# A change to a kernel

A Trainium2 kernel in raw Bass. Each change is traced through the code before it is run; then its result is given, and at the end why.

## The inputs

From the reference program:

~~~python
kernel_name = 'mk_cond_seq_d1_seqx_r2_b22e02'
~~~

The reference program's inputs, by name, type and shape:

~~~text
x: float32 [2, 2048, 576]
cond_1152: float32 [2, 576]
L0_cond_W_qkv: float32 [576, 1728]
L0_cond_b_qkv: float32 [1728]
L0_cond_W_proj: float32 [576, 576]
L0_cond_b_proj: float32 [576]
L0_cond_W_fc1: float32 [576, 2304]
L0_cond_b_fc1: float32 [2304]
L0_cond_W_fc2: float32 [2304, 576]
L0_cond_b_fc2: float32 [576]
L0_cond_W_ada: float32 [576, 3456]
L0_cond_b_ada: float32 [3456]
~~~

## The kernel

This version passes the check below. Parts that the changes do not touch are left out, as marked.

~~~python
from contextlib import ExitStack
import numpy as np
import concourse.bass as bass
from concourse import mybir
F = mybir.dt.float32
R = mybir.dt.float32r
ALU = mybir.AluOpType
ACT = mybir.ActivationFunctionType
AX = mybir.AxisListType
B = 2
L = 2048
C = 576
H = 16
D = 36
# ... lines 15 to 24 left out
VW = D + 1
# ... lines 26 to 28 left out
UQ = 8
# ... lines 30 to 43 left out
class Scope:
    def __init__(self, nc, ctx, tag, top, side="left"):
        self.nc, self.ctx, self.tag, self.top, self.side = nc, ctx, tag, top, side
    def sb(self, name, shape, dt=F):
        return self.ctx.enter_context(self.nc.sbuf_tensor(f"{self.tag}_{name}", shape, dt, side=self.side))
    def ps(self, name, shape):
        return self.ctx.enter_context(self.nc.psum_tensor(f"{self.tag}_{name}", shape, F))
    def sem(self, name):
        return self.top.enter_context(self.nc.semaphore(f"{self.tag}_s_{name}"))
    def sems(self, name, n):
        return [self.sem(f"{name}{i}") for i in range(n)]
# ... lines 55 to 64 left out
class GatedWeights:
    def __init__(self, S, b):
# ... lines 67 to 72 left out
        self.g, self.hi, self.lo, self.z = S.sem(f"wg{b}"), S.sem(f"hi{b}"), S.sem(f"lo{b}"), S.sem(f"wz{b}")
# ... lines 74 to 91 left out
    def high(self, e, kt, stg):
        e.wait_ge(self.g, kt + 1)
        e.activation(self.wh[:, kt, :] if kt < 4 else self.wm[:, :], stg[kt % 2][:, :], ACT.Copy).then_inc(self.hi, 1)
# ... lines 95 to 101 left out
class Prefetch:
    def __init__(self, S, stg, gt, w, ah, al):
# ... lines 104 to 113 left out
        self.oc = [S.sb(f"oc{i}", [VW, 512]) for i in range(2)]
        self.s_o = S.sems("o", 2)
        self.s_who, self.s_sel, self.s_bc, self.s_gb = S.sem("who"), S.sem("sel"), S.sem("bc"), S.sem("gb")
        self.s_a, self.s_x, self.s_xg = S.sems("a", 2), S.sems("x", 2), S.sem("xg")
        self.s_ta, self.s_u, self.s_ah, self.s_al = S.sem("ta"), S.sem("u"), S.sem("ah"), S.sem("al")
        self.s_rz = S.sem("rz")
        self.s_si, self.s_rc, self.s_rh, self.s_rl, self.s_rr = (S.sem("si"), S.sem("rc"), S.sem("rh"), S.sem("rl"),
                                                                 S.sem("rr"))
# ... lines 122 to 128 left out
    def high(self, e, b):
        e.wait_ge(self.s_rc, 1 + 4 * b)
        e.activation(self.rh[:, :], self.si[:, :], ACT.Copy).then_inc(self.s_rh, 1)
# ... lines 132 to 167 left out
class LastBlock:
    def __init__(self, op, oa, ob, oc, s_pv, s_oa, s_oc, s_o):
        self.op, self.oa, self.ob, self.oc = op, oa, ob, oc
        self.s_pv, self.s_oa, self.s_oc, self.s_o = s_pv, s_oa, s_oc, s_o
        self.n = NH * 4
    def evict_odd(self, e):
        e.wait_ge(self.s_pv, 8 * self.n)
        e.wait_ge(self.s_oc, self.n - 2)
        e.activation(self.oa[:, :], self.op[64:64 + VW, :], ACT.Copy).then_inc(self.s_oa, 1)
    def evict_even(self, e):
        e.wait_ge(self.s_pv, 8 * self.n)
        e.wait_ge(self.s_oc, self.n - 2)
        e.tensor_copy(self.ob[:, :], self.op[0:VW, :]).then_inc(self.s_oa, 1)
    def evicted(self, e):
        e.wait_ge(self.s_oa, 2 * self.n)
    def add(self, e):
        self.evicted(e)
        e.wait_ge(self.s_o, 32 * (self.n // 2 - 1))
        e.tensor_tensor(self.oc[:, :], self.oa[:, :], self.ob[:, :], ALU.add).then_inc(self.s_oc, 1)
    def store(self, e, ot, sm):
        e.wait_ge(self.s_oc, self.n)
        e.dma_start(ot[C - D:C, T - 512:T], self.oc[0:D, :]).then_inc(self.s_o, 16)
        e.dma_start(sm[H - 1:H, T - 512:T], self.oc[D:D + 1, :]).then_inc(self.s_o, 16)
class Ahead:
    def __init__(self, S, hh, hl, b1, new, kf):
# ... lines 193 to 200 left out
        self.s_w, self.s_f1, self.s_b1, self.s_hs = S.sems("w", 4), S.sem("f1"), S.sem("b1"), S.sem("hs")
        self.s_whi, self.s_wlo = S.sem("whi"), S.sem("wlo")
# ... lines 203 to 214 left out
class FirstThird:
    def __init__(self, S, w0):
# ... lines 217 to 220 left out
        self.ld, self.hi, self.lo = S.sems("ld", 2), S.sem("hi"), S.sem("lo")
# ... lines 222 to 232 left out
    def high(self, e, kt, stg):
        e.wait_ge(self.ld[kt % 2], (16, 16, 32, 32, 64)[kt])
        e.activation(self.wh[:, kt, :] if kt < 4 else self.wm, stg[kt % 2][:, self.n], ACT.Copy).then_inc(self.hi, 1)
# ... lines 236 to 243 left out
def program(nc, x, cond, W_qkv, b_qkv, W_proj, b_proj, W_fc1, b_fc1, W_fc2, b_fc2, W_ada, b_ada, out):
# ... lines 245 to 250 left out
    vd = dram("vd", [NH, 128, 16 * VW])
# ... lines 252 to 259 left out
    with ExitStack() as top:
# ... lines 261 to 266 left out
        with ExitStack() as late:
            with ExitStack() as both:
                Q = Scope(nc, both, "q", top)
# ... lines 270 to 273 left out
                mx = Q.sb("mx", [128, 16, 4])
# ... lines 275 to 281 left out
                with ExitStack() as ctx:
                    tile = phase_qkv(nc, Scope(nc, ctx, "a", top), ident, adaT, eps, bq, sc, qs0, ks0, qb0, hh0, lo0,
                                     mx, nm, mh, ml, gd, xf, cond, W_ada, b_ada, W_qkv, b_qkv, qkh, qkl, vd)
# ... lines 285 to 295 left out
                with ExitStack() as last:
                    W = Prefetch(Scope(nc, last, "w", top), stg, gt, [w0, w1], ah0, al0)
                    with ExitStack() as ctx:
                        rest = phase_attention(nc, Scope(nc, ctx, "b", top), W, tile, ident, qs0, ks0, qb0, k1, mx, mh, ml,
                                                gd, W_proj, b_proj, xf, qkh, qkl, vd, ot, sm)
                    N = Ahead(Scope(nc, late, "n", top, "right"), [hh0, ah0], [lo0, al0],
                              mx[:, :, :].rearrange("p q k -> p (q k)")[:, 0:FF // 128], new, kf)
# ... lines 303 to 308 left out
def phase_qkv(nc, A, ident, adaT, eps, bq, sc, qs0, ks0, qb0, hh0, lo0, mx, nm, mh, ml, gd, xf, cond, W_ada,
# ... lines 310 to 339 left out
    vx = [A.sb(f"vx{i}", [128, H, 4, VW]) for i in range(2)]
# ... lines 341 to 345 left out
    s_wa, s_bad, s_am, s_row, s_tr, s_ad, s_gd = (A.sem("wa"), A.sem("bad"), A.sem("am"), A.sem("row"), A.sem("tr"),
                                                  A.sem("ad"), A.sem("gd"))
    s_x, s_wq, s_wv = A.sems("x", 2), A.sems("wq", KT), A.sems("wv", KT)
    s_cond, s_ident, s_cz = A.sem("cond"), A.sem("ident"), A.sem("cz")
    s_ct, s_sc, s_am0, s_row0 = A.sem("ct"), A.sem("sc"), A.sem("am0"), A.sem("row0")
    s_vhi, s_vlo, s_qhi, s_qlo = A.sem("vhi"), A.sem("vlo"), A.sem("qhi"), A.sem("qlo")
    s_q0, s_q1, s_s, s_mx = A.sem("q0"), A.sem("q1"), A.sem("s"), A.sem("mx")
    s_nm, s_mt, s_mh, s_m = A.sem("nm"), A.sem("mt"), A.sem("mh"), A.sem("m")
    s_bv, s_bn, s_st, s_sd, s_rs, s_xn = (A.sem("bv"), A.sem("bn"), A.sem("st"), A.sem("sd"), A.sem("rs"),
                                          A.sem("xn"))
    s_tp, s_hf, s_hh, s_lo = A.sem("tp"), A.sem("hf"), A.sem("hh"), A.sem("lo")
    s_mm, s_tf, s_tl, s_vc, s_on = A.sem("mm"), A.sem("tf"), A.sem("tl"), A.sem("vc"), A.sem("on")
# ... lines 358 to 371 left out
    def high(e, kt, cols, stg, s_w, s_hi):
        e.wait_ge(s_w[kt], (2 if cols is QK else 1) * (16 if kt < 4 else 32))
        e.activation(wh[:, kt, cols] if kt < 4 else wm[:, cols], stg[kt], ACT.Copy).then_inc(s_hi, 1)
# ... lines 375 to 394 left out
    def maxima(c, kind, n):
        k = (NF + 4) * (c - HCH - 2) + (n + 4 if kind == "qk" else n)
        return range(k, k + 1) if 0 <= k < 2 * UQ else range(0)
# ... lines 398 to 403 left out
    def sync(e):
# ... lines 405 to 472 left out
        for c in range(NCH):
# ... lines 474 to 477 left out
            for kind, n in steps(c):
                if kind == "qk":
                    vi, p = mod_step(c, n)
                    if vi is not None:
# ... lines 482 to 494 left out
                elif n == 3:
# ... lines 496 to 499 left out
                    e.dma_start(vd[b * H:(b + 1) * H, :, k * 4 * VW:(k + 1) * 4 * VW].rearrange("h p n -> p h n"),
# ... lines 501 to 517 left out
    def tensor(e):
# ... lines 519 to 548 left out
        def score_max(n):
# ... lines 550 to 554 left out
            for a in range(2):
                r = slice(64 * a, 64 * a + D)
                if n:
                    e.wait_ge(s_mx, 2 * n - 1 + a)
                e.matmul(sp[a][:, :], qs0[r, queries], ks0[r, keys], start=True, stop=True).then_inc(s_s, 1)
        def max_rows():
            e.wait_ge(s_nm, 1)
            e.wait_ge(s_mx, 4 * UQ)
# ... lines 563 to 599 left out
        def idle(n):
            for _ in range(n):
# ... lines 602 to 631 left out
        for c in range(NCH):
            h, l = hh[c % 2], lo[c % 2]
            for k, (kind, n) in enumerate(steps(c)):
                if kind == "qk":
                    vi, p = mod_step(c, n)
                    if vi is not None:
# ... lines 638 to 657 left out
    def vector(e):
# ... lines 659 to 744 left out
        for c in range(NCH):
            for k, (kind, n) in enumerate(steps(c)):
                if kind == "qk":
                    vi, p = mod_step(c, n)
                    if vi is not None:
                        modulation(vi, p)
                for m in maxima(c, kind, n):
                    for a in range(2):
                        e.wait_ge(s_s, 2 * m + a + 1)
                        k4 = m % 2 * 2 + a
                        e.tensor_reduce(mx[:, m // 2, k4:k4 + 1], sp[a][:, :], AX.X, ALU.max).then_inc(s_mx, 1)
                if (c, kind, n) == (NCH - 1, "v", 2):
                    e.wait_ge(s_mx, 4 * UQ)
                    e.tensor_reduce(nm[:, :], mx[:, 0:4, :], AX.X, ALU.max, negate=True).then_inc(s_nm, 1)
# ... lines 759 to 786 left out
    def scalar(e):
# ... lines 788 to 798 left out
                    e.wait_ge(s_lo, k - 1)
                if k == 0:
                    e.wait_ge(s_row0, 9)
                if k < 3:
                    e.activation(hh[0][:, kt, :], pt[j][:, :], ACT.Identity, bias=adaT[:, 0, kt, b:b + 1],
                                 scale=adaT[:, 1, kt, b:b + 1]).then_inc(s_hh, 1)
                e.activation(hf[j][:, :], pt[j][:, :], ACT.Identity, bias=adaT[:, 0, kt, b:b + 1],
                             scale=adaT[:, 1, kt, b:b + 1]).then_inc(s_hf, 1)
        e.wait_ge(s_ct, 1)
        e.activation(ex[:, :, :], cT[:, :, :], ACT.Exp, scale=-1.0).then_inc(s_sc, 1)
        def first_modulation():
            e.wait_ge(s_am0, 1)
            e.wait_ge(s_row0, 1)
            for j in range(2):
                e.activation(row0[64:66, j * HALF:(j + 1) * HALF], pm[2 + j][64:66, 0:HALF], ACT.Copy).then_inc(s_row0, 1)
            e.activation(row0[64:66, C:640], pm[3][64:66, HALF - 64:HALF], ACT.Copy).then_inc(s_row0, 1)
        for n in range(5):
            prepare(0, n)
        first_modulation()
        for kt in range(KT):
            high(e, kt, V, sv, s_wv, s_vhi)
            prepare(0, 5 + kt)
        e.wait_ge(s_bv, 32)
        for c in range(NCH):
            for k, (kind, n) in enumerate(steps(c)):
                if c == 0 and kind == "v":
                    for kt in range(n, n + 1 if n < 3 else KT):
                        high(e, kt, QK, sq, s_wq, s_qhi)
                elif (c, kind, n) == (NCH - 1, "v", 0):
                    e.activation(ex[:, 0, :], sc[:, 0, :], ACT.Exp)
                if kind == "qk" and not last(c, kind, n):
                    ft, j, u = c * NF + n, n % 2, c * UN + 8 + n
                    e.wait_ge(s_mm, u + 1)
                    used = tiles_before(ft)
                    if used:
                        e.wait_ge(s_qo[j], 32 * used)
                    e.activation(tf[j][:, :], pm[u % 4][:, :], ACT.Identity, bias=bq[:, n:n + 1])
                    e.activation(th[j][:, :], pm[u % 4][:, :], ACT.Identity, bias=bq[:, n:n + 1]).then_inc(s_tf, 1)
                if c + 1 < NCH:
                    for p in step(c, k):
                        prepare(c + 1, p)
    def gpsimd(e):
        def ones(i):
            e.memset(vx[i][:, :, :, D:D + 1].rearrange("p h t o -> p (h t) o"), 1.0).then_inc(s_on, 1)
        e.memset(ident[:, :], 0.0).then_inc(s_ident, 1)
        e.wait_ge(s_ident, 1)
        e.affine_select(out=ident[:, :], in_=ident[:, :], compare_op=ALU.not_equal, fill=1.0, base=0,
                        pattern=[[-1, 128]], channel_multiplier=1).then_inc(s_ident, 1)
        e.wait_ge(s_ident, 2)
        e.memset(wr[64:128, :].bitcast(F), 0.0).then_inc(s_ident, 1)
        e.wait_ge(s_ident, 3)
        e.wait_ge(s_am0, 1)
        ones(0)
        e.wait_ge(s_qlo, KT)
        ones(1)
        e.wait_ge(s_on, 2)
        e.wait_ge(s_vlo, KT)
        e.memset(ks0[:, LK:L].bitcast(F), 1.0).then_inc(s_on, 1)
    with nc.Block() as block:
        block.sync(sync)
        block.tensor(tensor)
        block.vector(vector)
        block.scalar(scalar)
        block.gpsimd(gpsimd)
    return LastTile(pm[(NCH * UN - 1) % 4][:, :], bq[:, NF - 1:NF], tf[0], th[0], tl[0], NCH * UN, s_mm, s_tf, s_tl, s_qo[0])
def phase_attention(nc, A, W, tile, ident, qs0, ks0, qb0, k1, mx, mh, ml, gd, W_proj, b_proj, xf, qkh, qkl, vd,
                    ot, sm):
    NB = 2
    NP = 8
    G = NH * 32
    NHB = G // 2
    NBLK = G // 8
    W0 = 24
    LAST = NHB // 2 - 8
    INV = NBLK // 2 + 6
    THERE = 2 * UQ
    oa = [A.sb(f"oa{i}", [VW, 512]) for i in range(2)]
    ob = [A.sb(f"ob{i}", [VW, 512]) for i in range(2)]
    nm = [A.sb(f"nm{i}", [128, VW]) for i in range(2)]
    qa, qb = [qs0, A.sb("qa1", [128, L], R)], [qb0, A.sb("qb1", [128, L], R)]
# ... lines 879 to 884 stand in the diff
    ring += [A.ps(f"st{i}", [128, 512]) for i in range(3, 7)]
# ... lines 886 to 891 stand in the diff
    plan, uses = [], []
    def use(kind, n):
        uses.append((kind, n))
        return len(uses) - 1
    todo = THERE
    for hb in range(NHB + 1):
        s = Step()
        s.hb, s.last = hb, None
        s.b = hb // 2 if hb % 2 == 0 else None
        s.late = plan[-1].last if plan else 1
        s.units, s.scores = [], []
        for kind in ("mx", "st", "st", "mx"):
            if kind == "st" and hb < NHB:
                x = 4 * hb + 2 * len(s.scores)
                s.scores.append((x, use("st", x), use("st", x + 1)))
            elif kind == "mx" and todo < 32 * NH:
                m = 2 * (todo - THERE)
                s.units.append((todo, use("mx", m), use("mx", m + 1)))
                todo += 1
                if todo % UQ == 0:
                    s.last = todo // UQ - 1
        s.slot = None if s.late is None else use("mh", s.late)
        s.turn = s.b - LAST - 1 if s.b is not None and LAST < s.b <= LAST + KT else None
        s.turned = None if s.turn is None else use("turn", s.turn)
        s.now = hb - 1 if hb else None
        s.block = (hb - 5) // 4 if hb > 4 and hb % 4 == 1 else None
# ... lines 918 to 930 stand in the diff
                e.wait_ge(W.s_u, n + 1)
    def loaded(e, h):
        if h:
            e.wait_ge(s_qk[h % NB], 256 * (h // NB + h % NB))
    def rows_there(e, p):
        h, u = divmod(p, 4)
        if p:
            e.wait_ge(s_m[h % NB], 64 * (4 * (h // NB) + u + (h % NB)))
    def weight(b):
        j, r = divmod(b - W0, 4) if b is not None else (-1, 0)
        return divmod(j, KT) if 0 <= j < 2 * KT and r == 0 else (None, None)
    def before(s, n):
        return None if s.b is None else s.b - n
    def sync(e):
        def load(h):
            i, b, hd = h % NB, h // H, h % H
            if h == 1:
                e.wait_ge(s_one, 1)
            else:
                e.wait_ge(s_st, 64 * (h - 1))
            if h == H:
                tile.stored(e)
            for rows, q, k in ((rows_a, qa[i], ka[i]), (rows_b, qb[i], kb[i])):
                for dst, r, src, f0, n, t, w in rows(q, k, qkh, qkl, hd * D, C + hd * D, b * L):
                    e.dma_start(dst[r:r + n, :].bitcast(F), src[f0:f0 + n, t:t + w]).then_inc(s_qk[i], 16)
        def load_v(h):
            if h > 1:
                e.wait_ge(s_pv, 32 * (h - 1))
            e.dma_start(vs[h % 2][:, :, :].rearrange("p k d -> p (k d)"), vd[h, :, :]).then_inc(s_v[h % 2], 16)
        def max_rows(p):
            h, u = divmod(p, 4)
            for j, m in enumerate((mh, ml)):
                e.wait_ge(s_mh, 2 * p - 1 + j)
                for r in (ROWS - 2 + j, 64 + ROWS - 2 + j):
                    e.dma_start(qb[h % NB][r:r + 1, u * 512:u * 512 + 512].bitcast(F), m[:, :].bitcast(F)).then_inc(
                        s_m[h % NB], 16)
        load_v(0)
        for b in range(2):
            e.dma_start(W.gt[:, b, :], gd[0, b, :].partition_broadcast(128)).then_inc(W.s_bc, 16)
            e.dma_start(W.gb[:, b, :], b_proj.partition_broadcast(128)).then_inc(W.s_bc, 16)
        tile.store(e, qkh, qkl)
        e.wait_ge(W.s_rz, 1)
        for s in plan:
            i, kt = weight(s.b)
            if i is not None:
                if i == 1 and kt < 2:
                    e.wait_ge(W.w[0].lo, KT)
                W.w[i].load(e, kt, W.stg, W_proj)
            if s.late is not None:
                max_rows(s.late)
            if s.hb < NHB:
                h, r = divmod(s.hb, 16)
                if r == 0 and h + 1 < NH:
                    load(h + 1)
                if r == 4 and h + 1 < NH:
                    load_v(h + 1)
            if s.block is not None:
                h, u = divmod(s.block, 4)
                hd, i = h % H, s.block % 2
                cols = slice((h // H) * L + u * 512, (h // H) * L + u * 512 + 512)
                e.wait_ge(s_oc, s.block + 1)
                e.dma_start(ot[hd * D:hd * D + D, cols], oc[i][0:D, :]).then_inc(s_o[i], 16)
                e.dma_start(sm[hd:hd + 1, cols], oc[i][D:D + 1, :]).then_inc(s_o[i], 16)
                if s.block == INV - 4:
                    for i in range(2):
                        e.wait_ge(s_o[i], 32 * NBLK // 4)
                    W.load_sums(e, 0, sm)
                elif s.block == INV + 4:
                    for c in range(HCH):
                        W.place(e, 0, c)
            if s.b == LAST - 2:
                W.load_tokens(e, 0, W.oi, ot)
            elif s.b == LAST + 1:
                e.wait_ge(W.s_sel, 5)
                W.load_x(e, 0, W.x1, xf)
        for i in range(NB):
            e.wait_ge(s_qk[i], 256 * (NH // NB - 1 + i))
            e.wait_ge(s_m[i], 64 * (4 * NH // NB - 1 + i))
        for i in range(2):
            e.wait_ge(s_v[i], 16 * NH // 2)
        e.wait_ge(W.s_a[0], 48)
        e.wait_ge(W.s_x[0], 16)
        e.wait_ge(W.s_bc, 64)
        e.wait_ge(W.s_si, 64)
        e.wait_ge(W.s_rr, 32 * HCH)
        for w in W.w:
            w.loaded(e)
    def tensor(e):
        def score_max(n, *slots):
            h, k = divmod(n, 32)
            q, c, i = k // 2, k % 2, h % NB
            queries, keys = slice(q * 128, q * 128 + 128), slice(c * 512, c * 512 + 512)
            if k == 0:
                loaded(e, h)
            for a in range(2):
                r = slice(64 * a, 64 * a + D)
                bank_free(e, slots[a])
                e.matmul(bank(slots[a])[:, :], qa[i][r, queries], ka[i][r, keys], start=True, stop=True).then_inc(s_s, 1)
        def max_rows(p, slot):
            e.wait_ge(s_nm, p + 2)
            bank_free(e, slot)
            e.matmul(bank(slot)[0:VW, 0:128], nm[p % 2][:, :], ident[:, :], start=True, stop=True).then_inc(s_mt, 1)
        def scores_t(x, *slots):
            h, p, j = x // 64, x // 16, x % 16 // 2
            i = h % NB
            if j == 0:
                rows_there(e, p)
            keys, queries = slice(j * 128, j * 128 + 128), slice(p % 4 * 512, p % 4 * 512 + 512)
            for a in range(2):
                r = slice(64 * a, 64 * a + 64)
                bank_free(e, slots[a])
                e.matmul(bank(slots[a])[:, :], ka[i][r, keys], qa[i][r, queries], start=True, stop=False)
            for a in range(2):
                r = slice(64 * a, 64 * a + ROWS)
                e.matmul(bank(slots[a])[:, :], kb[i][r, keys], qb[i][r, queries], start=False, stop=True).then_inc(s_st, 1)
        def products(g):
            h, blk, j = g // 32, g // 8, g % 8
            if g % 32 == 0:
                e.wait_ge(s_v[h % 2], 16 * (h // 2 + 1))
            if g == 0:
                e.wait_ge(tile.s_tf, NCH * NF)
            elif j == 0:
                e.wait_ge(s_oa, 2 * blk)
            e.wait_ge(s_p, 2 * g + 2)
            for a in range(2):
                ins = e.matmul(op[64 * a:64 * a + VW, :], vs[h % 2][:, j + 8 * a, :],
                               pt[g % NP][:, a * 512:a * 512 + 512], start=j == 0, stop=j == 7)
            ins.then_inc(s_pv, 1)
        def turn(kt, slot):
            e.wait_ge(W.s_sel, 5)
            e.wait_ge(W.s_rr, 32 * HCH)
            bank_free(e, slot)
            e.matmul(bank(slot)[:, :], W.sel[:, kt, :], W.rr[:, 0, :], start=True, stop=True).then_inc(W.s_ta, 1)
        for s in plan:
            for u in s.units[0:1]:
                score_max(*u)
            for x in s.scores:
# ... lines 1068 to 1093 stand in the diff
            e.tensor_reduce(nm[p % 2][:, 0:4], mx[:, q:q + 4, :], AX.X, ALU.max, negate=True).then_inc(s_nm, 1)
        def max_rows(p, slot):
            e.wait_ge(s_mt, p)
            rows_there(e, p - 1)
            src = bank(slot)[0:4, 0:128]
            e.tensor_copy(mh[:, :], src).then_inc(s_mh, 1)
            e.wait_ge(s_mh, 2 * p - 1)
            e.tensor_tensor(ml[:, :], src, mh[:, :].bitcast(F), ALU.subtract).then_inc(s_mh, 1)
        def select():
            e.memset(W.sel[:, :, :].bitcast(F), 0.0).then_inc(W.s_sel, 1)
            e.wait_ge(W.s_sel, 1)
            e.wait_ge(W.s_who, 3)
            cols, who = W.sel[:, :, :].rearrange("h k c -> h (k c)"), W.x1[0:H, 0, :]
            for r in (0, 64):
                e.tensor_copy(cols[r:r + H, 0:C], who).then_inc(W.s_sel, 1)
                e.tensor_copy(cols[r:r + H, C:640], who[:, 512:C]).then_inc(W.s_sel, 1)
        for t in nm:
            e.memset(t[:, :], 0.0).then_inc(s_nm, 1)
        row_max(1)
        for s in plan:
            if s.block is not None:
                i = s.block % 2
                e.wait_ge(s_pv, 8 * (s.block + 1))
                if s.block > 1:
                    e.wait_ge(s_oc, s.block - 1)
                e.tensor_copy(ob[i][:, :], op[0:VW, :]).then_inc(s_oa, 1)
            if s.hb == 0:
                tile.low(e)
            for u in s.units:
                score_max(*u)
                if u[0] % UQ == UQ - 1:
                    row_max(u[0] // UQ)
            if s.late is not None:
                max_rows(s.late, s.slot)
            if s.block == INV:
                W.invert(e, 0)
            if s.b == LAST:
                select()
            if s.turn is not None:
                e.wait_ge(W.s_ta, s.turn + 1)
                e.wait_ge(W.s_a[0], 48)
# ... lines 1135 to 1140 stand in the diff
            if g >= NP and a == 0:
                e.wait_ge(s_pv, g - NP + 1)
            e.activation(pt[g % NP][:, a * 512:a * 512 + 512], bank(k)[:, :], ACT.Exp, scale=SCALE).then_inc(s_p, 1)
        for s in plan:
            if s.block is not None:
                i = s.block % 2
                e.wait_ge(s_pv, 8 * (s.block + 1))
                if s.block > 1:
                    e.wait_ge(s_oc, s.block - 1)
# ... lines 1150 to 1155 stand in the diff
            if s.block == INV + 1:
                W.high(e, 0)
            i, kt = weight(before(s, 2))
            if i is not None:
                W.w[i].high(e, kt, W.stg)
            if s.turn is not None:
                e.wait_ge(W.s_u, s.turn + 1)
                e.activation(W.ah[:, s.turn, :], W.oi[:, s.turn, :], ACT.Copy).then_inc(W.s_ah, 1)
    def gpsimd(e):
        def low(kt):
            e.wait_ge(W.s_ah, kt + 1)
            if kt == 0:
                e.wait_ge(s_st, 64 * (NH - 1))
            if kt < 4:
                e.tensor_tensor(W.al[:, kt, :], W.oi[:, kt, :], W.ah[:, kt, :].bitcast(F), ALU.subtract).then_inc(
                    W.s_al, 1)
            else:
                e.wait_ge(W.s_al, kt)
                e.wait_ge(W.s_xg, 4)
                e.tensor_tensor(W.ah[64:128, kt, :], W.oi[64:128, kt, :], W.ah[64:128, kt, :].bitcast(F),
                                ALU.subtract).then_inc(W.s_al, 1)
                e.wait_ge(W.s_al, KT)
        def bias(t):
            e.wait_ge(W.s_x[0], 16)
            e.tensor_tensor(W.x1[:, t, :], W.x1[:, t, :], W.gb[:, 0, :], ALU.add).then_inc(W.s_xg, 1)
        e.memset(kb[1].bitcast(F), 1.0).then_inc(s_one, 1)
        e.memset(W.rr[:, :, :].bitcast(F), 0.0).then_inc(W.s_rz, 1)
        e.wait_ge(W.s_rz, 1)
        for w in W.w:
            w.zero(e)
        who = W.x1[0:H, 0, :]
        e.memset(who, 1.0).then_inc(W.s_who, 1)
        e.wait_ge(W.s_who, 1)
        e.affine_select(out=who, in_=who, compare_op=ALU.is_ge, fill=0.0, base=0, pattern=[[1, C]],
                        channel_multiplier=-D).then_inc(W.s_who, 1)
        e.wait_ge(W.s_who, 2)
        e.affine_select(out=who, in_=who, compare_op=ALU.is_ge, fill=0.0, base=D - 1, pattern=[[-1, C]],
                        channel_multiplier=D).then_inc(W.s_who, 1)
        e.wait_ge(W.s_bc, 64)
        for b in range(2):
            e.tensor_tensor(W.gb[:, b, :], W.gb[:, b, :], W.gt[:, b, :], ALU.mult).then_inc(W.s_gb, 1)
        e.wait_ge(W.s_gb, 2)
        for s in plan:
            if s.block is not None:
                i = s.block % 2
                e.wait_ge(s_oa, 2 * s.block + 2)
                if s.block > 1:
                    e.wait_ge(s_o[i], 32 * (s.block // 2))
                e.tensor_tensor(oc[i][:, :], oa[i][:, :], ob[i][:, :], ALU.add).then_inc(s_oc, 1)
            if s.block == INV + 2:
                W.low(e, 0)
            i, kt = weight(before(s, 1))
            if i is not None:
                W.w[i].gate(e, kt, W.stg, W.gt)
            i, kt = weight(before(s, 2))
            if i is not None:
                W.w[i].low(e, kt, W.stg)
            if s.b is not None and LAST + 2 <= s.b < LAST + 2 + KT:
                kt = s.b - LAST - 2
                if kt < 4:
                    bias(kt)
                low(kt)
    with nc.Block() as block:
        block.sync(sync)
        block.tensor(tensor)
        block.vector(vector)
        block.scalar(scalar)
        block.gpsimd(gpsimd)
    return LastBlock(op, oa[1], ob[1], oc[1], s_pv, s_oa, s_oc, s_o[1])
def phase_proj(nc, A, W, rest, first, N, ident, ks0, adaT, eps, gd, xf, ot, sm, W_fc1, b_fc1, hth, htl, hw,
               y1):
    gb, sel = W.gb, W.sel
    oi = [W.oi, N.oi]
    NR = 9
    hr = A.sb("hr", [128, NR, CH])
    x1 = [W.x1, A.sb("x11", [128, 4, C])]
    xn = A.sb("xn", [128, 4, 640])
    af = [A.sb(f"af{i}", [128, CH]) for i in range(3)]
    st = [A.sb(f"st{i}", [128, 4, 2, 6]) for i in range(2)]
    mv = [A.sb(f"mv{i}", [128, 4, 2]) for i in range(2)]
# ... lines 1236 to 1243 left out
    s_y, s_mm, s_x1, s_nb = A.sems("y", 2), A.sem("mm"), A.sem("xa"), A.sem("nb")
    s_bn, s_st, s_sd, s_rs, s_xn = A.sem("bn"), A.sem("st"), A.sem("sd"), A.sem("rs"), A.sem("xn")
    s_tb, s_hf, s_hh, s_hl = A.sem("tb"), A.sem("hf"), A.sem("hh"), A.sem("hl")
# ... lines 1247 to 1263 left out
    def beside(c):
        places = [[] for _ in range(8)]
# ... lines 1266 to 1295 left out
    slots = [(kind, c * KT + kt) for kind, c, kt in work() if kind in ("turn", "back")]
    place = {k: n for n, k in enumerate(slots)}
    def turned_free(e, kind, k):
        n = place[kind, k] - 4
        if n >= 0:
            was, j = slots[n]
# ... lines 1302 to 1319 left out
    def sync(e):
# ... lines 1321 to 1334 left out
        for kind, c, n in work():
# ... lines 1336 to 1352 left out
            elif kind == "project" and piece(c, n) is not None:
# ... lines 1354 to 1502 left out
    def scalar(e):
        def high(c, n):
# ... lines 1505 to 1508 left out
            e.activation(N.hh[c % 2][:, n, :], pt[place["back", k] % 4][:, :], ACT.Copy).then_inc(s_hh, 1)
        rest.evict_odd(e)
        for kind, c, n in work():
            i, k, b = c % 2, c * KT + n, c // HCH
            if kind == "project":
                if (c, n) == (1, 0):
                    W.high(e, 1)
                if n > 5 and piece(c, n - 6) is not None:
                    e.wait_ge(s_mm, 8 * HCH)
                    first.high(e, piece(c, n - 6), W.stg)
                elif n < 6 and c and piece(c - 1, n + 2) is not None:
                    e.wait_ge(s_mm, 8 * HCH)
                    first.high(e, piece(c - 1, n + 2), W.stg)
            elif kind == "turn":
# ... lines 1523 to 1525 left out
                e.activation(ah[i][:, n, :], af[k % 3][:, :], ACT.Copy).then_inc(s_ah, 1)
# ... lines 1527 to 1551 left out
    def gpsimd(e):
        rest.add(e)
        for kind, c, n in work():
# ... lines 1555 to 1572 left out
            elif kind == "project":
                if n > 5 and piece(c, n - 6) is not None:
                    e.wait_ge(s_mm, 8 * HCH)
                    first.low(e, piece(c, n - 6), W.stg)
                elif n < 6 and c and piece(c - 1, n + 2) is not None:
# ... lines 1578 to 1593 left out
def phase_mlp(nc, A, first, N, gd, hth, htl, hw, y1, y2, of, W_fc1, b_fc1, W_fc2, b_fc2):
# ... lines 1595 to 1614 left out
    s_hw, s_hhi, s_hlo = A.sem("hw"), A.sem("hhi"), A.sem("hlo")
    s_w, s_h, s_yi, s_yo = N.s_w, A.sems("h", 2), A.sems("yi", 2), A.sems("yo", 2)
    s_whi, s_wlo, s_c, s_gb, s_yb = N.s_whi, N.s_wlo, A.sem("c"), A.sem("gb"), A.sem("yb")
    s_f1 = N.s_f1
    ORDER = [0, NCH - 1] + list(range(1, NCH - 1))
    s_af, s_ah, s_al, s_f2, s_ug, s_y = (A.sem("af"), A.sem("ah"), A.sem("al"), A.sem("f2"),
                                               A.sem("ug"), A.sem("y"))
# ... lines 1622 to 1624 left out
    def piece(k):
        half, j = divmod(k, 24)
        if j < 15:
            g, kt = divmod(j, 5)
            cs, c0 = slice((g - 1) * G3, g * G3), half * FH + g * G3
# ... lines 1630 to 1635 left out
        return W_fc2, half * FH + j * 128, 128, 0, C, vh[:, j, :], vl[:, j, :]
# ... lines 1637 to 1648 left out
    def bank(n, f):
        ring = pf + pm if n == 0 else pf[0:1] + pm + pf[1:4]
        return ring[f % 8]
# ... lines 1652 to 1663 left out
    def pieces(n, f=None, m=None):
        if f is not None and n == NCH:
            return range(W2[1] + f, W2[1] + f + 1)
        if m is not None and n == NCH - 1:
            return range(W1[1] + 2 * m, min(W1[1] + 2 * m + 2, W2[1]))
        return range(0)
    def sync(e):
        def load_w(k):
            src, r0, rows, c0, cols, _, _ = piece(k)
# ... lines 1673 to 1742 left out
    def tensor(e):
# ... lines 1744 to 1750 left out
        def last_products(n):
# ... lines 1752 to 1754 left out
            for f in range(GROUP):
                w, c0 = (first.wr, f * 128) if f < 3 else (wr, (f - 3) * 128)
                if f % 2 == 0:
                    e.matmul(bank(n, f)[:, :], w[0:64, c0:c0 + 128], hh[i][0:64, 4, :], start=False,
                             stop=True).then_inc(s_f1, 1)
                else:
                    e.matmul(bank(n, f)[:, :], w[64:128, c0:c0 + 128], hx[i], start=False, stop=True).then_inc(s_f1, 1)
        for n in range(NN):
            i, half = n % 2, n // NCH
# ... lines 1764 to 1767 left out
            for f in range(4 if n == 0 else 0, NT):
                grouped = n % NCH and f < GROUP
                if n in (0, NCH) and f % 3 == 0:
                    e.wait_ge(s_whi, W1[half] + 5 * (f // 3 + 1) - DONE)
                    e.wait_ge(s_wlo, W1[half] + 5 * (f // 3 + 1) - DONE)
# ... lines 1773 to 1779 left out
                for p, (w, a) in enumerate(pairs[0:13] if grouped else pairs):
                    ins = e.matmul(bank(n, f)[:, :], w, a, start=p == 0, stop=p == 13)
# ... lines 1782 to 1785 left out
            for t in range(4):
                ts = slice(t * 128, t * 128 + 128)
                for n2 in range(2):
# ... lines 1789 to 1794 left out
                    for f in range(NT):
                        if t == 0 and n2 == 0:
                            if n in (0, NCH):
                                e.wait_ge(s_whi, W2[half] + f + 1 - DONE)
                                e.wait_ge(s_wlo, W2[half] + f + 1 - DONE)
# ... lines 1800 to 1855 left out
    def scalar(e):
        def high(k):
# ... lines 1858 to 1860 left out
            e.activation(hi, staged(k)[:, 0:cols], ACT.Copy).then_inc(s_whi, 1)
        def high_h(n, kt):
# ... lines 1863 to 1867 left out
            if kt == 4:
                e.activation(hx[n % 2], hw_in[64:128, kt, :].rearrange("p (k t) -> p k t", k=4), ACT.Copy)
            e.activation(hh[n % 2][:, kt, :], hw_in[:, kt, :], ACT.Copy).then_inc(s_hhi, 1)
        for n in range(NN):
            half = n // NCH
# ... lines 1873 to 1875 left out
            for f in range(NT):
# ... lines 1877 to 1882 left out
                e.activation(af[m % 2][:, :], bank(n, f)[:, :], ACT.Gelu_apprx_tanh,
                             bias=b1[:, half * NT + f:half * NT + f + 1]).then_inc(s_af, 1)
# ... lines 1885 to 1919 left out
~~~

## The check

Each version is built for the chip and then run in the instruction-level simulator with its race detector on. The run must end, and the outputs must be finite and agree with the reference within bounds. A version can fail by a data race, a semaphore race, a deadlock, NaN or inf, wrong values, a read of memory that it has not written, or a refusal by the build. The simulator fills memory that was never written with NaN and refuses most reads of bytes that still belong to an earlier tile.

## Change 1, to the kernel above

~~~diff
--- before.py
+++ after.py
@@ -879,6 +879,7 @@
     ka, kb = [ks0[:, 0:LK], k1[:, 0:LK]], [ks0[:, LK:L], k1[:, LK:L]]
     vs = [A.sb(f"vs{i}", [128, 16, VW]) for i in range(2)]
     pt = [A.sb(f"pt{i}", [128, 1024]) for i in range(NP)]
+    half = A.sb("half", [128, 258])
     oc = W.oc
     ring = [A.ps(f"st{i}", [128, 512]) for i in range(3)]
     op = A.ps("op", [128, 512])
@@ -886,6 +887,7 @@
     s_qk, s_m, s_v, s_o = A.sems("qk", NB), A.sems("m", NB), A.sems("v", 2), W.s_o
     s_one = A.sem("one")
     s_s, s_mx, s_nm, s_mt, s_mh = A.sem("s"), A.sem("mx"), A.sem("nm"), A.sem("mt"), A.sem("mh")
+    s_cp = A.sem("cp")
     s_st, s_p, s_pv, s_oa, s_oc = A.sem("st"), A.sem("p"), A.sem("pv"), A.sem("oa"), A.sem("oc")
     class Step:
         pass
@@ -918,13 +920,17 @@
         plan.append(s)
     def bank(k):
         return ring[k % 7]
+    def taken(m):
+        return m + m // 4 + (2 if m % 4 > 1 else 1)
     def bank_free(e, k):
         if k > 6:
             kind, n = uses[k - 7]
             if kind == "st":
                 e.wait_ge(s_p, n + 1)
             elif kind == "mx":
-                e.wait_ge(s_mx, n + 1)
+                e.wait_ge(s_mx, taken(n))
+                if n % 4 == 0:
+                    e.wait_ge(s_cp, n // 4 + 1)
             elif kind == "mh":
                 e.wait_ge(s_mh, 2 * n)
             else:
@@ -1068,26 +1074,39 @@
                 scores_t(*x)
             for u in s.units[1:2]:
                 score_max(*u)
+            if s.now is not None:
+                products(2 * s.now)
             if s.late is not None:
                 max_rows(s.late, s.slot)
+            if s.now is not None:
+                products(2 * s.now + 1)
             if s.turn is not None:
                 turn(s.turn, s.turned)
-            if s.now is not None:
-                for q in range(2):
-                    products(2 * s.now + q)
     def vector(e):
         def score_max(n, *slots):
             p, k = n // UQ, n % 32
             if p > 4:
                 e.wait_ge(s_nm, p - 2)
+            m = 2 * (n - THERE)
             for a in range(2):
                 col = k % 2 * 2 + a
-                e.wait_ge(s_s, 2 * (n - THERE) + a + 1)
-                e.tensor_reduce(mx[:, k // 2, col:col + 1], bank(slots[a])[:, :], AX.X, ALU.max).then_inc(s_mx, 1)
+                e.wait_ge(s_s, m + a + 1)
+                if k % 2 == 0 and a == 0:
+                    first_half(m, slots[0])
+                else:
+                    e.tensor_reduce(mx[:, k // 2, col:col + 1], bank(slots[a])[:, :], AX.X, ALU.max).then_inc(s_mx, 1)
+            if k % 2 == 0:
+                e.wait_ge(s_mx, taken(m))
+                e.wait_ge(s_cp, m // 4 + 1)
+                e.tensor_reduce(mx[:, k // 2, 0:1], half[:, 0:257], AX.X, ALU.max).then_inc(s_mx, 1)
+        def first_half(m, slot):
+            if m:
+                e.wait_ge(s_mx, taken(m) - 3)
+            e.tensor_reduce(half[:, 256:257], bank(slot)[:, 0:256], AX.X, ALU.max).then_inc(s_mx, 1)
         def row_max(p):
             e.wait_ge(s_nm, p + 1)
             if p > 1:
-                e.wait_ge(s_mx, 2 * (UQ * (p + 1) - THERE))
+                e.wait_ge(s_mx, 5 * (UQ * (p + 1) - THERE) // 2)
             if p > 2:
                 e.wait_ge(s_mt, p - 2)
             q = p % 4 * 4
@@ -1135,6 +1154,12 @@
                 e.tensor_tensor(W.oi[:, s.turn, :], bank(s.turned)[:, :], W.oi[:, s.turn, :], ALU.mult).then_inc(
                     W.s_u, 1)
     def scalar(e):
+        def second_half(n, slot, _):
+            m = 2 * (n - THERE)
+            e.wait_ge(s_s, m + 1)
+            if m:
+                e.wait_ge(s_mx, taken(m) - 3)
+            e.activation(half[:, 0:256], bank(slot)[:, 256:512], ACT.Copy).then_inc(s_cp, 1)
         def exps(x, k):
             g, a = divmod(x, 2)
             e.wait_ge(s_st, x + 1)
@@ -1150,6 +1175,8 @@
                 e.activation(oa[i][:, :], op[64:64 + VW, :], ACT.Copy).then_inc(s_oa, 1)
             if s.hb == 0:
                 tile.evict(e)
+            for u in s.units[0:1]:
+                second_half(*u)
             for x, *slots in s.scores:
                 for a in range(2):
                     exps(x + a, slots[a])
~~~

### Trace

**Step 1: the hunks in order.**
- Hunk 1 adds the SBUF buffer `half` [128, 258] fp32, 1032 bytes per partition.
- Hunk 2 adds the semaphore `s_cp`.
- Hunk 3 adds `taken(m)` and changes the "mx" arm of `bank_free` to wait `s_mx >= taken(n)`, plus `s_cp` when `n % 4 == 0`.
- Hunk 4, tensor: `products(2 * s.now)` moves before `max_rows`, and `products(2 * s.now + 1)` after it but before `turn`.
- Hunk 4, vector: for even k, the a == 0 reduction splits into `first_half` and a combining reduce. `row_max` waits for a new count.
- Hunk 5 adds scalar's `second_half`, which copies columns 256:512 of the score bank into `half[:, 0:256]`.
- Hunk 6 calls it on `s.units[0:1]` before the exponentials.

**Step 2: unit parity.** Is every unit given to `second_half` the even one? `todo` starts at THERE = 16, and each trip appends two units while `todo < 32 * NH`, an even limit. So `units[0]` has n = 16, 18, 20, … and `units[1]` is odd. `k = n % 32` has the same parity. With m = 2(n − 16), `units[0]` has m = 0, 4, 8, … and `units[1]` has m = 2, 6, …. The vector test `k % 2 == 0` and scalar's `units[0:1]` choose the same units. The triple (todo, slot, slot) fits `second_half(n, slot, _)`.

**Step 3: `s_mx` counts.** Vector's increments for a pair are first half, column 1, combine, column 2, column 3, five in all. `taken` gives 1, 2, 4, 5 for m = 0 to 3, and 6, 7, 9, 10 for 4 to 7. Combine is number 3, then 8. `row_max(2)` waits 5·(24−16)/2 = 20, which is four pairs. `row_max(3)` waits 40. The counts agree, and the only incrementer of `s_mx` is vector. `s_cp` is incremented by scalar alone, and m // 4 + 1 is 1, 2, 3, …. No foreign increment can satisfy these waits.

**Step 4: hazards on `half`.** The combine reads `half[:, 0:257]`. Column 256 is covered by `e.wait_ge(s_mx, taken(m))`, and columns 0:256 by `e.wait_ge(s_cp, m // 4 + 1)`. Column 257 is never read. Before overwriting, both writers wait `taken(m) - 3`: for m = 4 this is 3, the previous combine; for m = 8 it is 11 − 3 = 8, the second combine. Nothing unwritten is read, and the reuse of this single buffer is ordered.

**Step 5: `mx` reuse.** For p > 4 the wait `s_nm >= p - 2` still precedes all writes of the unit, the combine included. Two memsets and `row_max(1)` give 3, so `row_max(p - 4)` gives p − 2, the reduction that read the same four rows. This is closed by that unchanged line.

**Step 6: release of score banks.** A bank with m % 4 == 0 has two readers. The next matmul into it waits for `taken(n)`, the first half, and for `s_cp`, the second. Banks with m = 1, 2, 3 have one vector reader each, at 2, 4, 5. No matmul can overwrite a bank early.

**Step 7: the two readers of one bank against each other.** Are scalar's copy and vector's first reduction ordered? Vector does `e.wait_ge(s_s, m + a + 1)` with a = 0, then `e.wait_ge(s_mx, taken(m) - 3)`, and reads `bank(slot)[:, 0:256]`. Scalar does `e.wait_ge(s_s, m + 1)` and the same `s_mx` wait, and reads `bank(slot)[:, 256:512]`. For m = 0 both wait only for `s_s >= 1`. For m = 4 both wait for `s_s >= 5` and `s_mx >= 3`. Neither waits for the other: `s_cp` is waited on only before the combine, after the first half has been issued, and scalar's `s_mx` wait names the previous pair.

The tile is [128, 512] fp32, exactly one 2 KiB bank, and both reads cover all four quadrants. The Trainium skill's PSUM page says any two different engines on one bank × quadrant at once raise `PSUM_COLLISION`, ScalarE read with VectorE read included, at disjoint columns too. The column split therefore gives no protection; what separates readers is the bank or the 32-partition quadrant.

**Step 8: is there indirect ordering?** In trip hb = 0, scalar runs `tile.evict` and vector runs `tile.low` first. Their bodies are left out; an accidental order there would cover only that trip. In a middle trip without `s.block`, such as hb = 6, scalar comes from the exponentials of hb = 5 and vector from that trip's units. The next semaphore both need is the same matmul's `s_s`. No chain makes one read finish before the other begins. This recurs for all even units.

For comparison, the printed eviction of `op` uses rows 64:64+VW on scalar and 0:VW on vector. With VW = 37 these are partitions 64–100 and 0–36, in different quadrants, so that concurrent pair is clean.

**Step 9: deadlock from scalar's new wait or the moved products?** In a trip, tensor issues `units[0]` first, so scalar's `s_s` arrives without this trip's exponentials. Vector's combine needs only that scalar copy. `units[1]`'s second bank takes use k − 7, the first "mx" bank of the same trip, whose readers run early in both queues. `products(2 * s.now)` waits for `s_p` from the previous trip and, at j == 0, `s_oa` of a block evicted at the start of this trip, whose own `s_pv` came in the previous one. Vector's `max_rows` waits for `s_mt` behind that product, and the product needs nothing from `max_rows`. No cycle is found.

**Step 10: product order, legality and space.** The products remain in increasing g, so the accumulation from `start=j == 0` to `stop=j == 7` is intact; max rows and `turn` write `ring` banks, not `op`. Scalar copy from PSUM and vector reduce from PSUM or SBUF, all fp32, are legal. Growth is 1032 bytes, and the totals of SBUF and semaphores cannot be formed from the printed lines. The maximum of two halves equals the full maximum, so arithmetic is unchanged.

**Step 11: weighing.** Counts, buffer reuse and queue order hold. The fault is the unordered ScalarE and VectorE reads of the same PSUM bank and quadrants, met at the first even unit or soon after. The remaining doubt is whether the check reports a read against a read. The forecast is a PSUM bank conflict.

Verdict before the run: it fails with a data race (chance of passing: 22 in 100).

### Result

The version failed with a data race.

~~~text
PsumBankConflict: PSUM bank conflict (core 0): DVE READ(b_st0) and the earlier Activation READ(b_st0) both use PSUM bank 0, partitions 0-31, and nothing orders them: the earlier instruction is Activation instruction #211 and engine DVE is only synchronized with Activation instructions through #210.
Prior Instruction I-29319 : ACT Activation wait:S[b_s_s]>=1 out=[dt.float32@b_half_set:[[258, 128], [1, 256]]] in=[dt.float32@b_st0_set+256:[[512, 128], [1, 256]], 0, 1, 0] func=ActivationFunctionType.Copy  update:S[b_s_cp]++1
Current Instruction I-20742 : DVE TensorReduce wait:S[b_s_s]>=1 out=[dt.float32@b_half_set+256:[[258, 128], [1, 1]]] in=[dt.float32@b_st0_set:[[512, 128], [1, 256]]] op=AluOpType.max axis=AxisListType.X  update:S[b_s_mx]++1
~~~

## Trying a fix

Step 7 found this: `b_st0` is its shared score bank, Activation #211 is `second_half`, and the DVE read at `b_s_s>=1` is `first_half`; bank 0, partitions 0-31 meet unordered. The vector read must wait for the copy's `s_cp`, as the combine already does too late.

~~~diff
--- before.py
+++ after.py
@@ -1103,4 +1103,5 @@
             if m:
                 e.wait_ge(s_mx, taken(m) - 3)
+            e.wait_ge(s_cp, m // 4 + 1)
             e.tensor_reduce(half[:, 256:257], bank(slot)[:, 0:256], AX.X, ALU.max).then_inc(s_mx, 1)
         def row_max(p):
~~~

Each `first_half` now starts after scalar's copy from the same bank: m = 0, 4, 8 wait for `s_cp` 1, 2, 3. The copy needs only its matmul and the previous combine, so no new cycle appears, and every `s_mx` count and the space stay unchanged. The combine's own wait becomes redundant but harmless. The remaining risk is a fault hidden behind the first conflict, possibly in left-out code; the printed release and reuse waits look complete. Chance of passing: 89 in 100.

The patched version passed the check.

The run confirms that the added `s_cp` wait orders the two reads and that no second fault shows; it was not run on a chip. The patch cures the fault and keeps the split, but gives up the overlap of the two half reads. "The copy needs only its matmul and the previous combine" omits scalar's earlier queue. Making `second_half` wait for `s_mx >= taken(m)` is another place to mend, untested.

## Why change 1 failed

The deciding rule is on the Trainium skill's PSUM page: two engines must not be in one bank × quadrant at once, reads against reads included, and disjoint columns do not help. Before the change vector alone read each score bank of a maximum, so `s_s` and `bank_free` were enough. A run on a chip would go wrong if the reads overlap: the page reports `PSUM_COLLISION` and wrong data for this pairing (this kernel not run on one).

The trace in hindsight. The deciding step is 7. One wording in it is too wide: "`s_cp` is waited on only before the combine", but tensor also waits for it in `bank_free`, as step 6 states. That wait guards only a later matmul into the bank, so the conclusion stands.

The counts in steps 3, 4, 5 and 9 recount correctly. Step 8 rests partly on left-out bodies; the failing run shows that they do not order the hb = 0 pair.

Step 11's doubt is settled: the check reports a read against a read. The patched version ran to its end with every wait of the failing version and one more, which bears out step 9 on deadlock.

To carry over. When a change splits the reading of a PSUM tile between VectorE and ScalarE by columns, check whether both touch the same bank and 32-partition quadrant, and look for a wait, direct or through another engine, that starts one reader only after the other has finished: two waits on the same producer do not order them.
